# A change to a kernel

A Trainium2 kernel in raw Bass. Each change is traced through the code before it is run; then its result is given, and at the end why.

## The inputs

From the reference program:

~~~python
kernel_name = 'mk_prb_d1_jaxref_r4_a749c7'
~~~

The reference program's inputs, by name, type and shape:

~~~text
L0_attn_x: float32 [8, 512, 256]
L0_attn_Wq: float32 [256, 1024]
L0_attn_Wk: float32 [256, 1024]
L0_attn_Wv: float32 [256, 1024]
L0_attn_proj: float32 [64, 64]
L0_attn_Wo: float32 [1024, 256]
L0_attn_bo: float32 [256]
L0_ffn_g1: float32 [256]
L0_ffn_g2: float32 [256]
L0_ffn_wq: float32 [256, 256]
L0_ffn_wk: float32 [256, 64]
L0_ffn_wv: float32 [256, 64]
L0_ffn_wo: float32 [256, 256]
L0_ffn_gate: float32 [256, 4]
L0_ffn_w1: float32 [4, 256, 768]
L0_ffn_w2: float32 [4, 768, 256]
L0_ffn_w3: float32 [4, 256, 768]
~~~

## The kernel

This version passes the check below. Parts that the changes do not touch are left out, as marked.

~~~python
from contextlib import ExitStack
import concourse.bass as bass
from concourse import mybir
F32 = mybir.dt.float32
F32R = mybir.dt.float32r
BF16 = mybir.dt.bfloat16
ALU = mybir.AluOpType
ACT = mybir.ActivationFunctionType
AX = mybir.AxisListType.X
P = 128
B, S, D = 8, 512, 256
NJ = S // P
KT = D // P
# ... lines 14 to 16 left out
NH, NKV, HD = 16, 4, 16
NU = NH // 2
# ... lines 19 to 28 left out
NE, HID = 4, 768
NM = HID // P
NTOK = B * S
NN = NTOK // P
# ... lines 33 to 39 left out
class Steps:
    def __init__(self, sem, per):
        self.sem, self.per, self.b, self.k = sem, per, 0, 0
    def start(self, b):
        self.b, self.k = b, 0
    def link(self, eng, ins):
        self.k += 1
        assert self.k <= self.per, "more steps than counted"
        ins.then_inc(self.sem, 1)
        eng.wait_ge(self.sem, self.b * self.per + self.k)
    def end(self):
        assert self.k == self.per, (self.k, self.per)
def first(b):
    return isinstance(b, int) and b == 0
# ... lines 54 to 57 left out
def softmax_attention(nc, x, g1, wq, wk, wv, wo, ident_d, mask_d, cos_d, sin_d, qk_d, y2_d, y2_stored, ident, load_ahead, zero_ahead):
    x_v = x.rearrange("b (j p) d -> b p j d", p=P)
    y2_v = y2_d.rearrange("b (j p) d -> b p j d", p=P)
    qk_v = [d.rearrange("h (T p) t -> p T h t", p=P) for d in qk_d]
    with ExitStack() as ctx:
        def sb(name, shape, dt=F32):
            return ctx.enter_context(nc.sbuf_tensor(name, shape, dt))
        def sem(name):
            return ctx.enter_context(nc.semaphore(name))
        identb = sb("identb", [P, 2, P], BF16)
        maskb = sb("maskb", [P, 2, P], BF16)
        cos = sb("cos", [P, S])
        sin = sb("sin", [P, S])
        g1c = sb("g1c", [P, KT])
        WQ, WK, WV = 2 * D, 4 * 64, NKV * HD
# ... lines 73 to 78 stand in the diff
        vin = sb("vin", [P, 2, NJ])
        inv = sb("inv", [P, 2, NJ])
        vt = sb("vt", [P, NJ])
        sc = sb("sc", [P, NJ])
        mhalf = sb("mhalf", [P, 2 * NJ])
        xr = sb("xr", [P, NJ, D])
        xrT = [sb(f"xrT{i}", [P, KT, S], F32R) for i in range(2)]
        rc = sb("rc", [P, 3, S])
        rs = sb("rs", [P, 3, S])
        raw = rc[:, 0:KT, :]
        causal = sb("causal", [P, S])
        mask = causal[:, S - P:S]
        qk = sb("qk", [P, 2, 3, S], F32R)
        qs = [sb(f"qs{i}", [P, NU, S], F32R) for i in range(2)]
        kp = [sb(f"kp{i}", [P, 2, NKV, S], F32R) for i in range(2)]
        v32 = [sb(f"v32{i}", [P, NJ, NKV, 32]) for i in range(2)]
        vnew = sb("vnew", [P, NJ, NKV, HD])
        maxs = sb("maxs", [P, NJ, NH])
        negT = sb("negT", [NH, S], F32R)
        prob = sb("prob", [P, 2, 4, 1280])
        oT = sb("oT", [P, 2, S])
        rsum = sb("rsum", [P, NJ, 4])
        on2 = sb("on2", [P, NJ, D])
        o2T = [sb(f"o2T{i}", [P, KT, S], F32R) for i in range(2)]
        y2 = sb("y2", [P, NJ, D])
        ones = y2[0:1, 0:2, :].rearrange("p j d -> p (j d)").unsqueeze(1)
        ps = ctx.enter_context(nc.psum_tensor("ps", [P, 8, 512], F32))
        FRONT, MAXB, EXPB, PVB, TAILB = 0, 1, 4, 6, 7
# ... lines 107 to 116 stand in the diff
        roots_ready = sem("roots_ready")
        xr_ready = sem("xr_ready")
        ln_steps = Steps(sem("ln_step"), 7)
        front_psum = sem("front_psum")
        front_evac = sem("front_evac")
        front_hi = sem("front_hi")
# ... lines 123 to 129 stand in the diff
        max_psum = sem("max_psum")
        max_evac = sem("max_evac")
# ... lines 132 to 138 stand in the diff
        ot_recip = sem("ot_recip")
        ot_evac = sem("ot_evac")
        tail_psum = sem("tail_psum")
        tail_hi = sem("tail_hi")
        tail_evac = sem("tail_evac")
        NF, NM_, NX, NT = 9, 6 * NU, 5 * NU, 4
        STACKS = 1 + 2 * 3 + 2 * 3
# ... lines 146 to 152 left out
        def order(f, m, e, t):
            E = [("exp", u, k) for u in range(NU) for k in range(5)] if e is not None else []
            out, ready = [], []
            rows_at = (9, 10) if e is not None else (6, 7)
            front_at = [rows_at[1] + 2 + (7 * n // 2 if e is not None else 3 * n) + k for n in range(NF) for k in range(2)]
            def quad(n, last=""):
                return [("pv" + last, n, k) for k in range(len(PV_PIECES))] + [("ot" + last, n, 0)]
            def exp():
                if E:
                    _, u, k = E.pop(0)
                    while k == 0 and u % 2 == 0 and any(n <= u // 2 - 2 for _, n, _ in ready):
                        out.append(ready.pop(0))
# ... lines 165 to 170 stand in the diff
                if m is not None:
                    out.append(("max", i // 6, i % 6))
                if t is not None and e is not None and i in LAST_QUAD_AT:
                    out.append(quad(NQ - 1, "_last")[LAST_QUAD_AT.index(i)])
                if m is not None and i == VALUES_AT:
                    out.append(("values", 0, 0))
                if t is not None and i in TAIL_AT:
                    out.append(("tail", *divmod(TAIL_AT.index(i), 2)))
                if f is not None and i in rows_at:
                    out.append(("rows", 0, rows_at.index(i)))
                if i >= (EXP_FROM if m is not None else 3):
                    exp()
                if f is not None and i in front_at:
                    out.append(("front", *divmod(front_at.index(i), 2)))
                elif ready:
                    out.append(ready.pop(0))
                if len(ready) > 3:
                    out.append(ready.pop(0))
            while E:
                exp()
                if ready:
                    out.append(ready.pop(0))
            out += ready
            if m is not None:
                out.append(("shift", 0, 0))
# ... lines 196 to 198 left out
        def quad_batch(what, e, t, par):
            return (t, par) if what.endswith("_last") else (e, 1 - par)
        def front_bank(e, n):
            return ps[:, FRONT if e is not None or n % 2 == 0 else EXPB, :]
        def exp_banks(m):
# ... lines 204 to 209 stand in the diff
                    sp.dma_start(kp[1 - par][r:r + 1, a, :, :].bitcast(F32), ones.broadcast_to([1, NKV, S])).then_inc(ones_loaded[1 - par], 16)
            if f is not None:
                for i, T in enumerate(T_ORDER):
                    sp.wait_ge(parts_ready, 3 * f + 1 + i)
                    sp.dma_start(qk_v[1 - par][:, T, :, :], qk[:, :, T, :].bitcast(F32)).then_inc(parts_stored, 16)
                    if i == 1:
                        load_stacks(sp, f, e, par, 0)
# ... lines 217 to 219 left out
            if m is not None:
                sp.wait_ge(shift_evac, m + 1)
                for a in range(2):
                    r = 64 * a + SHIFT_ROW
                    sp.dma_start(qs[par][r:r + 1, :, :].bitcast(F32),
                                 negT[NU * a:NU * a + NU, :].bitcast(F32)).then_inc(shift_loaded, 16)
            if f is not None:
                load_stacks(sp, f, e, par, 1)
        def load_stacks(sp, f, e, par, half):
            q, k = qs[1 - par][:].bitcast(F32), kp[1 - par][:].bitcast(F32)
            us, gs = slice(4 * half, 4 * half + 4), slice(2 * half, 2 * half + 2)
# ... lines 231 to 245 stand in the diff
                    bank = front_bank(e, n)
                    if k:
                        pass
                    elif n and e is None:
                        if n > 1:
                            pe.wait_ge(front_evac, NF * f + (KT if n == KT else n - 1))
                        if n == KT and first(f):
                            pe.wait_ge(weights_ready, 2)
                    elif n:
                        pe.wait_ge(front_evac, NF * f + n)
                    elif m is not None:
                        if not first(m):
                            pe.wait_ge(shift_evac, m)
                        pe.wait_ge(front_evac, NF * f)
                    if n < KT:
                        pe.wait_ge(xr_ready, NJ * f + NJ)
                        for j in (2 * k, 2 * k + 1):
                            last = nc.tensor.transpose(bank[:, j * P:(j + 1) * P], xr[:, j, n * P:(n + 1) * P], ident[:])
                    elif n < 8:
                        T, rot = T_ORDER[(n - 2) // 2], n % 2
                        c = T * P + rot * D if T < 2 else WQ + rot * P
                        w = [wA[i][:, k, c:c + P] for i in range(2)]
                        last = mm3(nc, bank, w[0], w[1], xrT[0][:, k, :], xrT[1][:, k, :], k == 0, k == KT - 1)
                    else:
                        for j in (2 * k, 2 * k + 1):
                            for kt in range(KT):
                                l = [xrT[i][:, kt, j * P:(j + 1) * P] for i in range(2)]
                                w = [wA[i][:, kt, WQ + WK:] for i in range(2)]
                                last = mm3(nc, bank[:, j * WV:(j + 1) * WV], l[0], l[1], w[0], w[1],
                                           kt == 0, kt == KT - 1)
                    if k:
                        last.then_inc(front_psum, 1)
                elif what == "max":
                    j, heads = MUNITS[k]
                    i = 6 * n + k
# ... lines 281 to 287 stand in the diff
                    for x, a in enumerate(heads):
                        last = nc.tensor.matmul(ps[:, MAXB + i % 3, x * w:(x + 1) * w], qs[par][:, n, j * P:(j + 1) * P],
                                                kp[par][:, a, n // 2, 0:w], start=(x == 0), stop=(nh == 1))
                    if nh == 2:
                        diag = ps[:, MAXB + i % 3, 0:nh * w].rearrange("p (a k) -> p a k", k=w)[:, :, w - P:w]
                        last = nc.tensor.matmul(diag, identb[:, 0, :], maskb[:], start=False, stop=True)
                    last.then_inc(max_psum, 1)
                elif what == "shift":
                    pe.wait_ge(front_evac, NF * ((f if f is not None else B - 1) + 1))
                    if not first(m):
                        pe.wait_ge(shift_evac, m)
                    pe.wait_ge(max_evac, NM_ * (m + 1))
# ... lines 300 to 302 left out
                elif what == "exp":
# ... lines 304 to 310 left out
                    for a, kt in XUNITS[k]:
                        w = S - kt * P
                        nc.tensor.matmul(ps[:, banks[i % len(banks)], at:at + w], kp[1 - par][:, a, n // 2, kt * P:(kt + 1) * P],
                                         qs[1 - par][:, n, kt * P:], start=(at == 0), stop=False)
                        starts.append(at // P)
# ... lines 316 to 319 left out
                elif what in ("pv", "pv_last"):
                    b, vp = quad_batch(what, e, t, par)
# ... lines 322 to 327 left out
                    for i in PV_PIECES[k]:
                        w = S - i * P
                        for s in range(4):
                            last = nc.tensor.matmul(ps[32 * s:32 * s + 32, PVB, i * P:], v32[vp][:, i, n, :],
# ... lines 332 to 336 left out
                elif what in ("ot", "ot_last"):
                    b, _ = quad_batch(what, e, t, par)
# ... lines 339 to 361 left out
                                       wO[0][:, kt, :], wO[1][:, kt, :], kt == 0, kt == KT - 1)
                    if k:
                        last.then_inc(tail_psum, 1)
        def act_part(act, f, m, e, t, par):
            for what, n, k in order(f, m, e, t):
# ... lines 367 to 372 stand in the diff
                    q = n // 2
                    if n % 2 == 0 and k == 0 and not (first(e) and q < 2):
                        act.wait_ge(pv_done, NQ * e + q - 1)
                    s, banks = 2 * (n % 2), exp_banks(m)
# ... lines 377 to 383 left out
                    nc.scalar.activation(o, w, ACT.Exp, scale=HD ** -0.5).then_inc(exp_done, 1)
                elif what in ("pv", "pv_last") and k == len(PV_PIECES) - 1:
                    b, _ = quad_batch(what, e, t, par)
# ... lines 387 to 389 left out
                    nc.scalar.copy(oT[:, n % 2, :], ps[:, PVB, :]).then_inc(pv_evac, 1)
                elif what == "tail" and n < KT and k:
                    act.wait_ge(tail_psum, NT * t + n + 1)
                    nc.scalar.copy(o2T[0][:, n, :], ps[:, TAILB, :]).then_inc(tail_hi, 1)
        def dve_part(dve, f, m, e, t, par):
            for what, n, k in order(f, m, e, t):
# ... lines 396 to 402 stand in the diff
                    nc.vector.tensor_copy(v32[par][:, :, :, 0:HD], vnew[:]).then_inc(v_ready, 1)
                elif what == "stats" and k < 2:
                    if k == 0:
                        ln_steps.start(f)
                        dve.wait_ge(x_loaded, 16 * (f + 1))
                    for j in (2 * k, 2 * k + 1):
                        last = nc.vector.bn_stats(st[:, j, :], x_sb[:, j, :])
                    ln_steps.link(dve, last)
                    nc.vector.memset(sc[:, 0:1], 0.0)
                elif what == "stats":
                    for j in range(NJ - 1):
                        nc.vector.bn_aggr(mv[:, j, :], st[:, j, :])
                    ln_steps.link(dve, nc.vector.bn_aggr(mv[:, NJ - 1, :], st[:, NJ - 1, :]))
                    var = mv[:, :, 1:2].rearrange("p j o -> p (j o)")
                    ln_steps.link(dve, nc.vector.tensor_scalar(vin[:, 0, :], var, LN_EPS, None, ALU.add))
# ... lines 418 to 423 stand in the diff
                        ln_steps.link(dve, nc.vector.tensor_tensor(sc[:], inv[:, 0, :], inv[:, 1, :], ALU.mult))
                        ln_steps.end()
                    for j in (2 * k, 2 * k + 1):
# ... lines 427 to 433 stand in the diff
                        nc.vector.tensor_tensor(xrT[1][:, n, :], bank, xrT[0][:, n, :].bitcast(F32),
                                                ALU.subtract).then_inc(front_evac, 1)
                    elif n < 8:
                        T, rot = T_ORDER[(n - 2) // 2], n % 2
                        dve.wait_ge(front_psum, NF * f + n + 1)
# ... lines 439 to 442 left out
                    else:
                        dve.wait_ge(front_psum, NF * f + n + 1)
                        nc.vector.tensor_copy(vnew[:], bank[:, 0:NJ * WV].rearrange("p (j g c) -> p j g c", j=NJ, c=HD)
                                              ).then_inc(front_evac, 1)
                elif what == "max":
# ... lines 448 to 455 stand in the diff
                        last = nc.vector.tensor_reduce(maxs[:, j, n:n + NU + 1:NU], scores.rearrange("p (a k) -> p a k", k=w),
                                                       AX, ALU.max)
                    else:
                        c = heads[0] * NU + n
                        last = nc.vector.tensor_tensor_reduce(scores, scores, causal[:, S - w:S], 1.0, -3.0e38,
                                                              ALU.add, ALU.max, maxs[:, j, c:c + 1])
                    last.then_inc(max_evac, 1)
                elif what == "shift":
# ... lines 464 to 467 left out
                elif what in ("ot", "ot_last"):
                    b, _ = quad_batch(what, e, t, par)
                    dve.wait_ge(ot_psum, NQ * b + n + 1)
                    o = ps[:, TAILB, :].rearrange("p (j s c) -> p j s c", j=NJ, s=4)
                    nc.vector.reciprocal(rsum[:], o[:, :, :, HD]).then_inc(ot_recip, 1)
                    dve.wait_ge(ot_recip, NQ * b + n + 1)
                    nc.vector.tensor_tensor(on2[:, :, n * 64:(n + 1) * 64].rearrange("p j (s c) -> p j s c", s=4),
                                            o[:, :, :, 0:HD], rsum[:].unsqueeze(3).broadcast_to([P, NJ, 4, HD]),
                                            ALU.mult).then_inc(ot_evac, 1)
                elif what == "tail" and k:
# ... lines 478 to 481 left out
                    else:
                        dve.wait_ge(tail_psum, NT * t + n + 1)
                        if n == KT and not first(t):
                            dve.wait_ge(y2_stored, 16 * t)
                        j = 2 * (n - KT)
# ... lines 487 to 494 stand in the diff
            for c in range(2):
                nc.vector.tensor_copy(identb[:, c, :], ident[:])
                last = nc.vector.tensor_copy(maskb[:, c, :], mask)
            last.then_inc(weights_ready, 1)
            dve.wait_ge(weights_loaded, 16 * 4)
            for kt in range(KT):
                ins = nc.vector.tensor_scalar(raw[:, kt, 0:D + 2 * WV], raw[:, kt, 0:D + 2 * WV],
# ... lines 502 to 510 stand in the diff
                nc.vector.tensor_copy(hi[:, kt, 0:D], raw[:, kt, 0:D])
                nc.vector.tensor_copy(hi[:, kt, WQ + WK:], raw[:, kt, D + WV:D + 2 * WV])
                for src, at, n in ((qv, D, D), (kv, WQ + P, WV), (kv, WQ + P + WV, WV)):
                    dst = hi[:, kt, at:at + n].rearrange("p (h c) -> p h c", c=HD)
                    nc.vector.tensor_scalar(dst[:, :, 0:8], src[:, :, 8:16], -1.0, None, ALU.mult)
                    nc.vector.tensor_copy(dst[:, :, 8:16], src[:, :, 0:8])
# ... lines 517 to 522 stand in the diff
                kv = raw[:, kt, D:D + WV].rearrange("p (h c) -> p h c", c=HD)
                for src, at, n in ((raw[:, kt, 0:D], 0, D), (raw[:, kt, D:D + WV], WQ, WV),
                                   (raw[:, kt, D:D + WV], WQ + WV, WV), (raw[:, kt, D + WV:D + 2 * WV], WQ + WK, WV)):
                    nc.vector.tensor_tensor(lo[:, kt, at:at + n], src, h32[:, at:at + n], ALU.subtract)
                for src, at, n in ((qv, D, D), (kv, WQ + P, WV), (kv, WQ + P + WV, WV)):
                    dst = lo[:, kt, at:at + n].rearrange("p (h c) -> p h c", c=HD)
                    h = h32[:, at:at + n].rearrange("p (h c) -> p h c", c=HD)
                    nc.vector.scalar_tensor_tensor(out=dst[:, :, 0:8], in0=src[:, :, 8:16], scalar=-1.0, in1=h[:, :, 0:8],
                                                   op0=ALU.mult, op1=ALU.subtract)
                    nc.vector.tensor_tensor(dst[:, :, 8:16], src[:, :, 0:8], h[:, :, 8:16], ALU.subtract)
            nc.vector.tensor_tensor(wO[1][:], on2[:, 0:KT, :], wO[0][:].bitcast(F32), ALU.subtract).then_inc(weights_ready, 1)
# ... lines 534 to 555 stand in the diff
                if i == 0 and not first(f):
                    pool.wait_ge(parts_stored, 16 * 3 * f)
                parts_steps.link(pool, nc.gpsimd.tensor_tensor(qk[:, 0, T, :], rc[:, T, :], rs[:, T, :], ALU.add))
                parts_steps.link(pool, nc.gpsimd.tensor_tensor(rc[:, T, :], rc[:, T, :], rs[:, T, :], ALU.add))
                nc.gpsimd.tensor_tensor(qk[:, 1, T, :], rc[:, T, :], qk[:, 0, T, :].bitcast(F32),
                                        ALU.subtract).then_inc(parts_ready, 1)
            parts_steps.end()
        def program(eng, part):
# ... lines 564 to 567 left out
            for m in range(3, B - 1, 2):
                part(eng, m + 1, m, m - 1, m - 2, 1)
                part(eng, m + 2, m + 1, m, m - 1, 0)
            part(eng, None, B - 1, B - 2, B - 3, 1)
            part(eng, None, None, B - 1, B - 2, 0)
            part(eng, None, None, None, B - 1, 1)
        block = ctx.enter_context(nc.Block())
        @block.sync
        def _(sp):
# ... lines 577 to 579 left out
            sp.dma_start(raw[:, :, 0:D], wq.rearrange("(k p) n -> p k n", p=P)).then_inc(weights_loaded, 16)
            sp.dma_start(raw[:, :, D:D + WV], wk.rearrange("(k p) n -> p k n", p=P)).then_inc(weights_loaded, 16)
            sp.dma_start(raw[:, :, D + WV:D + 2 * WV], wv.rearrange("(k p) n -> p k n", p=P)).then_inc(weights_loaded, 16)
# ... lines 583 to 585 left out
            load_ahead(sp)
            program(sp, sync_part)
        @block.tensor
        def _(pe):
            pe.wait_ge(ident_loaded, 16 * 2)
# ... lines 591 to 601 stand in the diff
            zero_ahead()
            program(dve, dve_part)
def linear_attention(nc, x, wk, wv, wo, bo, sel_d, g2, gate, w1, w2, w3, route, y2_d, xf_d, w_d, out, ident, pblk, qs,
                     plan, ahead_loaded, y2_stored, z_stored, r1_stored, xf_stored, wh_stored, wl_stored):
    def tiles(ap):
        return ap.rearrange("b (j p) d -> b p j d", p=P)
    def rows(ap):
        return ap[0:NTOK, :].rearrange("(b j p) d -> b p j d", p=P, j=NJ)
    x_v, y2_v = tiles(x), tiles(y2_d)
    out_v, xf_v = rows(out), rows(xf_d)
    with ExitStack() as ctx:
        def sb(name, shape, dt=F32):
            return ctx.enter_context(nc.sbuf_tensor(name, shape, dt))
        def sem(name):
            return ctx.enter_context(nc.semaphore(name))
        bob = sb("bob", [P, D])
        mhalf = sb("mhalf2", [P, NJ])
        WQ, WK, WV = ([sb(f"{n}{i}", [P, KT, INNER], F32R) for i in range(2)] for n in ("WQ", "WK", "WV"))
# ... lines 620 to 628 left out
        xnT = [sb(f"xnT{i}", [P, KT, S], F32R) for i in range(2)]
        kf = sb("kf", [P, 2, INNER])
        va = sb("va", [P, 2, NP_, PW])
        rt = sb("rt", [P, 2 * KT * S])
# ... lines 633 to 649 left out
        qf = sb("qf", [P, NP_, S])
        rdT = sb("rdT", [P, S], F32R)
        NQR = 4
        kvf = qs[:, 0:2, :].rearrange("p a (q c) -> p (a q) c", c=P)
        rd, rh = qs[:, 3, :], qs[:, 2, :].bitcast(F32R)
        QS = [sb(f"QS{i}", [P, NP_, S], F32R) for i in range(2)]
        xfT = rt[:, 0:KT * S].rearrange("p (k t) -> p k t", k=KT)
        raw = rt[:, KT * S:KT * S + HID]
        rc = rt[:, KT * S:KT * S + R_IOTA]
# ... lines 659 to 670 left out
        sr, hi, lo = (piece(2 * NN).rearrange("p (n r) -> p n r", r=2) for _ in range(3))
# ... lines 672 to 704 left out
        zeros_ready = sem("zeros2_ready")
# ... lines 706 to 709 left out
        x_loaded = sem("x2_loaded")
# ... lines 711 to 714 left out
        ln_steps = Steps(sem("ln2_step"), 2)
# ... lines 716 to 749 left out
        n_steps = Steps(sem("norm3_step"), 3)
# ... lines 751 to 757 left out
        route_steps = Steps(sem("route_step"), 24)
# ... lines 759 to 768 left out
        plan_steps = Steps(sem("plan_step"), 3)
# ... lines 770 to 798 left out
        def out_bank(e, i):
            return YB if e < B - 1 else RING + i
        def pe_out(pe, e, j):
            if j == 0:
                pe.wait_ge(qs_lo, NP_ * (e + 1))
                pe.wait_ge(kw_lo, NKW * (e + 1))
                if e < B - 1:
                    pe.wait_ge(lg_ready, e + 2)
            elif j == 2 and e < B - 1:
# ... lines 808 to 821 left out
        def pe_part(pe, b, n):
            pe.wait_ge(ring_evac_dve, NRD * b + KT)
            for u in range(16):
                j, w, half = u // 4, (WK, WK, WV, WV)[u % 4], u % 2
                ring_free(pe, b, u)
                for kt in range(KT):
                    l = [xnT[i][:, kt, j * P:(j + 1) * P] for i in range(2)]
                    r = [w[i][:, kt, half * 512:(half + 1) * 512] for i in range(2)]
# ... lines 830 to 949 left out
        def pe_totals(pe):
            pe.wait_ge(tables_made, 2)
            pe.wait_ge(sel_ready, 1)
            pe.wait_ge(qs_ready, NP_ * (B - 1))
# ... lines 954 to 959 left out
        def pe_table(pe, c):
            if c == 0:
                pe.wait_ge(y_evac, 2 * (B - 1))
# ... lines 963 to 968 left out
        def act_turn(act, n):
            for kt in range(KT):
                act.wait_ge(ring_psum, NR * n + kt + 1)
                nc.scalar.copy(xnT[0][:, kt, :], ps[:, RING + kt, :]).then_inc(t_hi, 1)
        def act_high(act, e, p):
            act.wait_ge(qs_ready, NP_ * e + p + 1)
            nc.scalar.copy(QS[0][:, p, :], qs[:, p % NQR, :]).then_inc(qs_hi, 1)
        HIGH_BEFORE = ((), (), (0,), (1,), (2, 3, 4), (5,), (6, 7), ())
        def act_part(act, b, n):
            for j in range(NJ):
                if NJ * b + j >= 2:
                    act.wait_ge(kv_psum, NJ * b + j - 1)
                for h in range(2):
# ... lines 982 to 985 left out
                    nc.scalar.copy(va_heads[:, 8 * (j % 2) + 4 * h:8 * (j % 2) + 4 * h + 4, :, :],
# ... lines 987 to 993 left out
            if n is None:
# ... lines 995 to 997 left out
                nc.scalar.copy(TOT, ps[:, DB, 0:P]).then_inc(tot_ready, 1)
            act.wait_ge(kv_psum, NJ * (b + 1))
            for bank in range(3):
                m = min(3, NP_ - 3 * bank)
                for a in range(2):
                    r, c = slice(LD * a, LD * a + LD), LD * a
                    last = nc.scalar.copy(kvf[r, 3 * bank:3 * bank + m, c:c + LD],
# ... lines 1005 to 1007 left out
            for a in range(2):
                nc.scalar.copy(diagonal(KV[0], a), diagonal(kvt, a)).then_inc(kv_hi, 1)
            act_unit(act, 4 * b + 2)
            for i in range(NKW):
# ... lines 1012 to 1017 left out
                nc.scalar.copy(KW[0][:, 2 * i:2 * i + 2, :], ps[:, DB + i % 2, :].rearrange("p (a d) -> p a d", a=2)
                               ).then_inc(kw_hi, 1)
            act_unit(act, 4 * b + 3)
        def act_xf(act, b, kt):
# ... lines 1022 to 1024 left out
            nc.scalar.copy(xfT[:, kt, :], ps[:, YB, :]).then_inc(xt_evac, 1)
        def act_unit(act, k):
# ... lines 1027 to 1031 left out
            e, kind, half = k // 6, k % 6 // 2, k % 2
            if kind < 2:
                nc.scalar.activation(whi[:], raw, ACT.Copy, scale=g2c[:, half:half + 1])
                nc.scalar.activation(raw, raw, ACT.Copy, scale=g2c[:, half:half + 1]).then_inc(unit_hi, 1)
            else:
                nc.scalar.copy(whi[:], raw).then_inc(unit_hi, 1)
        def pool_unit(pool, k):
# ... lines 1039 to 1043 left out
            nc.gpsimd.tensor_tensor(wlo[:], raw, whi[:].bitcast(F32), ALU.subtract).then_inc(unit_lo, 1)
        def sync_raw(sp, k):
# ... lines 1046 to 1051 left out
            e, kind, half = k // 6, k % 6 // 2, k % 2
            src = w2[e, half * 3 * P:(half + 1) * 3 * P, :].rearrange("(m p) n -> p m n", p=P) if kind == 2 else \
                (w1, w3)[kind][e, half * P:(half + 1) * P, :]
            dst = raw.rearrange("p (m n) -> p m n", n=D) if kind == 2 else raw
            sp.dma_start(dst, src).then_inc(raw_loaded, 16)
        def sync_unit(sp, k):
            if k >= UNITS:
                return
            e, kind, half = k // 6, k % 6 // 2, k % 2
            for h, (t, ready, stored) in enumerate(((whi, unit_hi, wh_stored), (wlo, unit_lo, wl_stored))):
                sp.wait_ge(ready, k + 1)
                if kind == 2:
                    dst = w_d[e, :, W2_AT + (h * NM + 3 * half) * D:W2_AT + (h * NM + 3 * half + 3) * D]
                    sp.dma_start(dst, t[:].bitcast(F32)).then_inc(stored, 16)
                else:
                    at = (h * KT + half) * NC * 512
# ... lines 1068 to 1074 left out
        def act_rd(act, e):
            act.wait_ge(rd_ready, e + 1)
            nc.scalar.copy(rh, rd).then_inc(rd_hi, 1)
        wq_raw = qs[:].rearrange("p a n -> p (a n)").rearrange("p (k n) -> p k n", k=KT)
# ... lines 1079 to 1083 left out
        def dve_stats(dve, n):
            ln_steps.start(n)
            dve.wait_ge(x_loaded, 16 * (n + 1))
# ... lines 1087 to 1115 left out
        def dve_scale(dve, e, p):
# ... lines 1117 to 1119 left out
            nc.vector.tensor_tensor(qs[:, p % NQR, :], ps[:, DB + p % 2, :], qf[:, p, :], ALU.mult).then_inc(qs_ready, 1)
        SCALE_AFTER = ((), (), (), (0, 1, 2), (3,), (4, 5, 6), (7,), ())
        def dve_part(dve, b, n):
# ... lines 1123 to 1166 left out
            for bank in range(3):
                m = min(3, NP_ - 3 * bank)
                sums = ps[:, KVB + bank, 0:m * PW].rearrange("p (q c) -> p q c", c=PW)[:, :, LD:LD + 1]
                last = nc.vector.tensor_tensor(kss[:, 3 * bank:3 * bank + m, :], hm[:, 3 * bank:3 * bank + m, :],
                                               sums.broadcast_to([P, m, CT]), ALU.mult)
# ... lines 1172 to 1218 left out
        def dve_tables(dve):
# ... lines 1220 to 1227 left out
            nc.vector.tensor_copy(nv[:, :, :, 0], rc[:, R_ID:R_ID + NN].unsqueeze(2).broadcast_to([P, NN, 2])
                                  ).then_inc(tables_made, 1)
        def wide(ap):
            return ap.unsqueeze(2).broadcast_to([P, NN, NE])
        def dve_choose(dve):
            s = route_steps
            s.start(0)
            dve.wait_ge(lg_ready, B)
            dve.wait_ge(gate_psum, B)
# ... lines 1237 to 1243 left out
            for r in range(NE):
                if r:
                    last = nc.vector.tensor_tensor(over[:, :, 0:r, r], pr[:, :, r:r + 1].broadcast_to([P, NN, r]),
                                                   pr[:, :, 0:r], ALU.is_gt)
                if r < NE - 1:
                    k = NE - 1 - r
                    last = nc.vector.tensor_tensor(over[:, :, r + 1:NE, r], pr[:, :, r:r + 1].broadcast_to([P, NN, k]),
# ... lines 1251 to 1265 left out
        def dve_place(dve):
# ... lines 1267 to 1269 left out
            s.link(dve, nc.vector.tensor_tensor(full, counts.unsqueeze(2).broadcast_to([P, NE, NN]),
                                                rc[:, R_FULL:R_FULL + NN].unsqueeze(1).broadcast_to([P, NE, NN]), ALU.is_gt))
# ... lines 1272 to 1275 left out
            last = nc.vector.scalar_tensor_tensor(out=slot, in0=ts.unsqueeze(1).broadcast_to([P, NN, NE]), scalar=float(P),
# ... lines 1277 to 1283 left out
            s.link(dve, nc.vector.tensor_scalar(hi, sr, 0.5 - P / 2, 1.0 / P, ALU.add, ALU.mult))
            s.link(dve, nc.vector.tensor_scalar(hi, hi, MAGIC, None, ALU.add))
            s.link(dve, nc.vector.tensor_scalar(hi, hi, MAGIC, None, ALU.subtract))
            s.link(dve, nc.vector.scalar_tensor_tensor(out=lo, in0=hi, scalar=-float(P), in1=sr,
# ... lines 1288 to 1291 left out
        def dve_table(dve, c):
            i = c % 2
            if c == 0:
                dve.wait_ge(kv_psum, NJ * B)
# ... lines 1296 to 1299 left out
            nc.vector.tensor_tensor(eq, iota[:, 0:TILES].unsqueeze(1).broadcast_to([P, CH, TILES]),
                                    chunk(hi, c).unsqueeze(2).broadcast_to([P, CH, TILES]), ALU.is_equal).then_inc(eq_ready, 1)
            nc.vector.tensor_tensor(hot[i], iota.unsqueeze(1).broadcast_to([P, CH, P]),
                                    chunk(lo, c).unsqueeze(2).broadcast_to([P, CH, P]), ALU.is_equal).then_inc(tab_ready, 1)
            dve.wait_ge(eq_ready, c + 1)
            val = nv[:, c * CH // 2:(c + 1) * CH // 2, :, :].rearrange("p n r v -> p (n r) v")
            nc.vector.tensor_tensor(tab[i], eq.unsqueeze(2).broadcast_to([P, CH, 2, TILES]),
                                    val.unsqueeze(3).broadcast_to([P, CH, 2, TILES]), ALU.mult).then_inc(tab_ready, 1)
        def dve_plan(dve):
            s = plan_steps
            s.start(0)
            s.link(dve, nc.vector.tensor_tensor(before_t, iota[:, 0:TILES].unsqueeze(2).broadcast_to([P, TILES, 3]),
                                                ts[:, 1:NE].unsqueeze(1).broadcast_to([P, TILES, 3]), ALU.is_ge))
            s.link(dve, nc.vector.reduce_sum(ef, before_t, AX))
            dve.wait_ge(qs_lo, NP_ * B)
# ... lines 1315 to 1330 left out
        def dve_finish(dve, e):
# ... lines 1332 to 1338 left out
            for p in range(NP_ // 2, NP_):
                dve.wait_ge(qs_hi, NP_ * e + p + 1)
                nc.vector.tensor_tensor(QS[1][:, p, :], qs[:, p % NQR, :], QS[0][:, p, :].bitcast(F32),
# ... lines 1342 to 1348 left out
        def pool_rnorm(pool, b):
            pool.wait_ge(ms_ready, b + 1)
            nc.gpsimd.tensor_tensor(inv3[:], ms[:], mhalf[:], ALU.pow).then_inc(roots3_ready, 1)
            pool.wait_ge(roots3_ready, b + 1)
            pool.wait_ge(r1_stored, 16 * (b + 1))
            nc.gpsimd.tensor_tensor(r1[:], r1[:], inv3[:].unsqueeze(2).broadcast_to([P, NJ, D]), ALU.mult).then_inc(xf_ready, 1)
# ... lines 1355 to 1358 left out
        def pool_norm(pool, n):
            pool.wait_ge(stats_ready, n + 1)
            nc.gpsimd.tensor_tensor(inv[:], vin[:], mhalf[:], ALU.pow).then_inc(roots_ready, 1)
        def pool_bias(pool, b):
            pool.wait_ge(xb_loaded, 16 * (b + 1))
            nc.gpsimd.tensor_tensor(xb[:], xb[:], bob[:].unsqueeze(1).broadcast_to([P, NJ, D]),
                                    ALU.add).then_inc(xb_ready, 1)
        def pool_load(pool, n):
# ... lines 1367 to 1369 left out
            pool.dma_start(xn[:], x_v[n]).then_inc(x_loaded, 16)
# ... lines 1371 to 1388 left out
        def pool_low(pool, e, pairs):
            for p in pairs:
                pool.wait_ge(qs_hi, NP_ * e + p + 1)
                nc.gpsimd.tensor_tensor(QS[1][:, p, :], qs[:, p % NQR, :], QS[0][:, p, :].bitcast(F32),
# ... lines 1393 to 1404 left out
        def sync_part(sp, b, n):
# ... lines 1406 to 1418 left out
            sp.dma_start(xb[:], x_v[b]).then_inc(xb_loaded, 16)
# ... lines 1420 to 1423 left out
        def program(eng, part):
            for b in range(B - 1):
                part(eng, b, b + 1)
            part(eng, B - 1, None)
        block = ctx.enter_context(nc.Block())
        @block.sync
        def _(sp):
# ... lines 1431 to 1434 left out
            sp.wait_ge(y2_stored, 16 * B)
            sync_load(sp, 0)
            sp.dma_start(bob[:], bo.rearrange("(a d) -> a d", a=1).broadcast_to([P, D])).then_inc(bob_loaded, 16)
# ... lines 1438 to 1444 left out
        def _(pe):
# ... lines 1446 to 1469 left out
            pe.wait_ge(zeros_ready, 2)
            program(pe, pe_part)
            pe_finish(pe, B - 1)
        @block.scalar
        def _(act):
            for i, w in enumerate((WQ, WK)):
# ... lines 1476 to 1478 left out
                nc.scalar.copy(qf[:, 0:2, :], ps[:, 0:2, :]).then_inc(turned_copied, 1)
                if i:
                    act.wait_ge(wv_loaded, 16)
                    nc.scalar.copy(WV[0][:], va_k).then_inc(wv_hi_made, 1)
                act.wait_ge(folded, i + 1)
                for kt in range(KT):
                    nc.scalar.copy(w[0][:, kt, :].rearrange("p (b n) -> p b n", b=2),
# ... lines 1486 to 1488 left out
            nc.scalar.copy(WO[0][:], wo_raw).then_inc(wo_hi_made, 1)
            act.wait_ge(lo_made, 2)
            act.wait_ge(pool_lo_made, 1)
            act.wait_ge(zeros_ready, 2)
            act.wait_ge(gate_loaded, 16 * 2)
            program(act, act_part)
            act_finish(act, B - 1)
        @block.gpsimd
        def _(pool):
            nc.gpsimd.memset(mhalf[:], -0.5).then_inc(mhalf_ready, 1)
# ... lines 1499 to 1510 left out
            pool_low(pool, B - 1, range(NP_ // 2))
            pool_z(pool, B - 1)
        @block.vector
        def _(dve):
# ... lines 1515 to 1530 left out
            nc.vector.memset(hm[:], 0.0).then_inc(zeros_ready, 1)
            dve.wait_ge(zeros_ready, 1)
# ... lines 1533 to 1535 left out
            last.then_inc(zeros_ready, 1)
            dve.wait_ge(zeros_ready, 2)
# ... lines 1538 to 1560 left out
            dve_finish(dve, B - 1)
def experts(nc, ident, xf_d, w_d, out, plan, z_stored, r1_stored, xf_stored, wh_stored, wl_stored):
    idx, wts, eoff, need = plan
    with ExitStack() as ctx:
        def sb(name, shape, dt=F32):
            return ctx.enter_context(nc.sbuf_tensor(name, shape, dt))
        def sem(name):
            return ctx.enter_context(nc.semaphore(name))
# ... lines 1569 to 1574 left out
        NX, NY = 4, 3
# ... lines 1576 to 1687 left out
        def act_x(act, i):
# ... lines 1689 to 1691 left out
            nc.scalar.copy(xT[0][i % 2][:], ps[:, XB, 0:D].rearrange("p (k t) -> p k t", k=KT)).then_inc(x_hi, 1)
        def act_tiles(act):
            act_x(act, 0)
            for s in range(NS + 2):
# ... lines 1696 to 1701 left out
                if 1 <= s <= NS:
# ... lines 1703 to 1706 left out
                    nc.scalar.copy(hT[0][k % NHR][:], ps[:, TB + k % 2, 0:2 * P]).then_inc(h_hi, 1)
# ... lines 1708 to 1753 left out
        def _(pool):
            nc.gpsimd.memset(xt[NX - 1], 0.0).then_inc(pad_zero, 1)
            pool.wait_ge(xf_stored, 16 * B)
            pool.wait_ge(pad_stored, 16 * 2)
            pool.wait_ge(z_stored, 16 * B)
            pool.wait_ge(r1_stored, 16 * B)
# ... lines 1760 to 1772 left out
def build(nc, t, out):
    qk_d = [nc.dram_tensor(f"qk_scratch{i}", (2, 3 * P, S), F32).ap() for i in range(2)]
    y2_d = nc.dram_tensor("y2_scratch", (B, S, D), F32).ap()
    xf_d = nc.dram_tensor("xf_scratch", (NTOK + P, D), F32).ap()
    w_d = nc.dram_tensor("w_scratch", (NE, P, W2_AT + 2 * NM * D), F32).ap()
    with ExitStack() as ctx:
        ident, pblk, qs = (ctx.enter_context(nc.sbuf_tensor(name, shape, F32))
                           for name, shape in (("ident", [P, P]), ("pblk", [P, P]), ("qs", [P, 4, S])))
        plan = [qs[:, 0, i * 72:i * 72 + TILES].bitcast(dt) for i, dt in
                enumerate((mybir.dt.uint32, F32, mybir.dt.int32, mybir.dt.int32))]
        pblk_zero, ahead_loaded, y2_stored, z_stored, r1_stored, xf_stored, wh_stored, wl_stored = (
            ctx.enter_context(nc.semaphore(name)) for name in ("pblk_zero", "ahead_loaded", "y2_stored", "z_stored", "r1_stored",
                                                               "xf_stored", "wh_stored", "wl_stored"))
        def load_ahead(sp):
            sp.dma_start(qs[:].rearrange("p a n -> p (a n)").rearrange("p (k n) -> p k n", k=KT),
# ... lines 1788 to 1796 left out
        linear_attention(nc, t['L0_attn_x'], t['L0_attn_Wk'], t['L0_attn_Wv'], t['L0_attn_Wo'], t['L0_attn_bo'], t['sel'],
                         t['L0_ffn_g2'], t['L0_ffn_gate'], t['L0_ffn_w1'], t['L0_ffn_w2'], t['L0_ffn_w3'], t['route'],
                         y2_d, xf_d, w_d, out, ident, pblk, qs, plan, ahead_loaded,
                         y2_stored, z_stored, r1_stored, xf_stored, wh_stored, wl_stored)
        experts(nc, ident, xf_d, w_d, out, plan, z_stored, r1_stored, xf_stored, wh_stored, wl_stored)
def constants():
# ... lines 1803 to 1810 left out
    inv_freq = (np.float32(1.0) / np.float32(10000.0) ** (np.arange(0, HD, 2, dtype=np.float32) / np.float32(HD)))
    angle = (np.arange(S, dtype=np.float32)[:, None] * inv_freq.astype(np.float32)[None, :]).astype(np.float32)
    angle = np.tile(np.concatenate([angle, angle], axis=-1).T, (P // HD, 1))
# ... lines 1814 to 1831 left out
def kernel(**inputs):
# ... lines 1833 to 1843 left out
    return r.results[0]["out"][:NTOK].reshape(B, S, D)
~~~

## The check

Each version is built for the chip and then run in the instruction-level simulator with its race detector on. The run must end, and the outputs must be finite and agree with the reference within bounds. A version can fail by a data race, a semaphore race, a deadlock, NaN or inf, wrong values, a read of memory that it has not written, or a refusal by the build. The simulator fills memory that was never written with NaN and refuses most reads of bytes that still belong to an earlier tile.

## Change 1, to the kernel above

~~~diff
--- before.py
+++ after.py
@@ -73,6 +73,7 @@
         wA = [sb(f"wA{i}", [P, KT, WQ + WK + WV], F32R) for i in range(2)]
         wO = [sb(f"wO{i}", [P, KT, D], F32R) for i in range(2)]
         zrow = sb("zrow", [2, 1, S])
+        zcol = sb("zcol", [P, 1])
         x_sb = sb("x_sb", [P, NJ, D])
         st = sb("st", [P, NJ, 6])
         mv = sb("mv", [P, NJ, 2])
@@ -107,10 +108,11 @@
         ident_loaded = sem("ident_loaded")
         consts_loaded = sem("consts_loaded")
         weights_loaded = sem("weights_loaded")
-        pool_prep = Steps(sem("pool_prep_step"), 2)
+        pool_prep = Steps(sem("pool_prep_step"), 1)
         dve_prep = Steps(sem("dve_prep_step"), 2)
         weights_ready = sem("weights_ready")
         zeros_ready = sem("zeros_ready")
+        pool_ready = sem("pool_ready")
         ones_loaded = [sem(f"ones_loaded{i}") for i in range(2)]
         x_loaded = sem("x_loaded")
         stats_ready = sem("stats_ready")
@@ -123,7 +125,7 @@
         parts_ready = sem("parts_ready")
         parts_steps = Steps(sem("parts_step"), 6)
         parts_stored = sem("parts_stored")
-        stacked = [sem(f"stacked{i}") for i in range(2)]
+        stacked = [[sem(f"stacked{i}{h}") for h in range(2)] for i in range(2)]
         shift_psum = sem("shift_psum")
         shift_evac = sem("shift_evac")
         v_ready = sem("v_ready")
@@ -132,7 +134,6 @@
         shift_loaded = sem("shift_loaded")
         exp_psum = sem("exp_psum")
         exp_done = sem("exp_done")
-        causal_zero = sem("causal_zero")
         pv_done = sem("pv_done")
         pv_evac = sem("pv_evac")
         ot_psum = sem("ot_psum")
@@ -165,6 +166,12 @@
                     out.append(("exp", u, k))
                     if k == 2 and u and u % 2 == 0:
                         ready.extend(quad(u // 2 - 1))
+            if first(m):
+                out.append(("values", 0, 0))
+                out += [("stats", 0, k) for k in range(3)] + [("rows", 0, k) for k in range(2)]
+                out += [("front", n, k) for n in range(NF) for k in range(2)]
+                out += [("max", i // 6, i % 6) for i in range(NM_)]
+                return out + [("shift", 0, 0)]
             for i in range(NM_):
                 if f is not None and i in STATS_AT:
                     out.append(("stats", 0, STATS_AT.index(i)))
@@ -204,6 +211,7 @@
             return (EXPB, EXPB + 1) if m is not None else (EXPB, EXPB + 1, MAXB, MAXB + 1, MAXB + 2)
         def sync_part(sp, f, m, e, t, par):
             if f is not None and e is None:
+                sp.wait_ge(pool_ready, 2)
                 sp.wait_ge(zeros_ready, 2 - par)
                 for a in range(2):
                     r = 64 * a + SHIFT_ROW
@@ -231,15 +239,15 @@
             if e is not None:
                 sp.wait_ge(exp_psum, NX * e + NX // 2 * (half + 1))
             sp.dma_start(q[SHIFT_ROW:SHIFT_ROW + 65:64, us, :],
-                         zrow[:].broadcast_to([2, NU // 2, S])).then_inc(stacked[half], 16)
+                         zrow[:].broadcast_to([2, NU // 2, S])).then_inc(stacked[1 - par][half], 16)
             sp.wait_ge(parts_stored, 16 * (3 * f + 2 + half))
             for a in range(2):
                 for r, h in PARTS_Q:
                     src = qk_d[1 - par][h, 0:NH * HD, :].rearrange("(u a c) t -> a c u t", a=2, c=HD)
-                    sp.dma_start(q[64 * a + r:64 * a + r + HD, us, :], src[a][:, us, :]).then_inc(stacked[half], 16)
+                    sp.dma_start(q[64 * a + r:64 * a + r + HD, us, :], src[a][:, us, :]).then_inc(stacked[1 - par][half], 16)
                 for r, h in PARTS_K:
                     src = qk_d[1 - par][h, NH * HD:(NH + NKV) * HD, :].rearrange("(g c) t -> c g t", c=HD)
-                    sp.dma_start(k[64 * a + r:64 * a + r + HD, a, gs, :], src[:, gs, :]).then_inc(stacked[half], 16)
+                    sp.dma_start(k[64 * a + r:64 * a + r + HD, a, gs, :], src[:, gs, :]).then_inc(stacked[1 - par][half], 16)
         def pe_part(pe, f, m, e, t, par):
             for what, n, k in order(f, m, e, t):
                 if what == "front":
@@ -281,7 +289,7 @@
                     if i == 0 and isinstance(m, int) and m < 2:
                         pe.wait_ge(ones_loaded[par], 32)
                     if i % (6 * NU // 2) == 0:
-                        pe.wait_ge(stacked[i // (6 * NU // 2)], 16 * STACKS * (m + 1))
+                        pe.wait_ge(stacked[par][i // (6 * NU // 2)], 16 * STACKS * (m // 2 + 1))
                     if not (first(m) and i < 3):
                         pe.wait_ge(max_evac, NM_ * m + i - 2)
                     w, nh = (j + 1) * P, len(heads)
@@ -367,6 +375,8 @@
                 if what == "front" and n < KT and k:
                     act.wait_ge(front_psum, NF * f + n + 1)
                     nc.scalar.copy(xrT[0][:, n, :], front_bank(e, n)).then_inc(front_hi, 1)
+                    if first(f) and n == KT - 1:
+                        zero_stacks(1)
                 elif what == "exp":
                     i = 5 * n + k
                     act.wait_ge(exp_psum, NX * e + i + 1)
@@ -396,7 +406,7 @@
                 bank = front_bank(e, n)
                 if what == "values":
                     if first(m):
-                        dve.wait_ge(zeros_ready, 1)
+                        dve.wait_ge(pool_ready, 2)
                     if not (isinstance(m, int) and m < 2):
                         dve.wait_ge(pv_done, NQ * (m - 1))
                     dve.wait_ge(front_evac, NF * (m + 1))
@@ -418,6 +428,8 @@
                     ln_steps.link(dve, nc.vector.reciprocal(vt[:], vin[:, 0, :]))
                     ln_steps.link(dve, nc.vector.tensor_tensor(vt[:], vt[:], var, ALU.mult))
                     nc.vector.tensor_scalar(vin[:, 1, :], vt[:], RMS_EPS, None, ALU.add).then_inc(stats_ready, 1)
+                    if first(f):
+                        prepare_weights(dve)
                 elif what == "rows":
                     if k == 0:
                         dve.wait_ge(roots_ready, f + 1)
@@ -427,7 +439,7 @@
                         nc.vector.tensor_scalar(xr[:, j, :], x_sb[:, j, :], mv[:, j, 0:1], sc[:, j:j + 1],
                                                 ALU.subtract, ALU.mult).then_inc(xr_ready, 1)
                     if first(f) and k:
-                        prepare_weights(dve)
+                        split_weights()
                 elif what == "front" and k:
                     if n < KT:
                         dve.wait_ge(front_hi, KT * f + n + 1)
@@ -448,8 +460,6 @@
                     j, heads = MUNITS[k]
                     i = 6 * n + k
                     dve.wait_ge(max_psum, NM_ * m + i + 1)
-                    if first(m) and i == 0:
-                        dve.wait_ge(causal_zero, 1)
                     w = (j + 1) * P
                     scores = ps[:, MAXB + i % 3, 0:w * len(heads)]
                     if len(heads) == 2:
@@ -487,8 +497,8 @@
                         nc.vector.tensor_copy(y2[:, j:j + 2, :],
                                               ps[:, TAILB, :].rearrange("p (j d) -> p j d", j=2)).then_inc(tail_evac, 1)
         def zero_stacks(i):
-            nc.gpsimd.memset(qs[i][:].bitcast(F32), 0.0)
-            nc.gpsimd.memset(kp[i][:].bitcast(F32), 0.0).then_inc(zeros_ready, 1)
+            nc.scalar.copy(qs[i][:].rearrange("p u t -> p (u t)"), zcol[:].broadcast_to([P, NU * S]))
+            nc.scalar.copy(kp[i][:].rearrange("p a g t -> p (a g t)"), zcol[:].broadcast_to([P, 2 * NKV * S])).then_inc(zeros_ready, 1)
         def prepare_weights(dve):
             dve.wait_ge(ident_loaded, 16 * 2)
             dve.wait_ge(consts_loaded, 16 * 3)
@@ -502,9 +512,6 @@
                                               g1c[:, kt:kt + 1], None, ALU.mult)
             dve_prep.link(dve, ins)
             hi, lo = wA
-            q = raw[:, :, 0:D]
-            def halves(ap):
-                return ap.rearrange("p k (h c) -> p k h c", c=HD)
             for kt in range(KT):
                 qv = raw[:, kt, 0:D].rearrange("p (h c) -> p h c", c=HD)
                 kv = raw[:, kt, D:D + WV].rearrange("p (h c) -> p h c", c=HD)
@@ -517,6 +524,8 @@
                 for at in (WQ, WQ + WV):
                     nc.vector.tensor_copy(hi[:, kt, at:at + WV], raw[:, kt, D:D + WV])
             dve_prep.link(dve, nc.vector.tensor_copy(wO[0][:], on2[:, 0:KT, :]))
+        def split_weights():
+            hi, lo = wA
             for kt in range(KT):
                 h32 = hi[:, kt, :].bitcast(F32)
                 qv = raw[:, kt, 0:D].rearrange("p (h c) -> p h c", c=HD)
@@ -534,22 +543,12 @@
         def pool_part(pool, f, m, e, t, par):
             if f is None:
                 return
-            if not first(f):
-                pool.wait_ge(xr_ready, NJ * f)
-                pool.dma_start(x_sb[:], x_v[f]).then_inc(x_loaded, 16)
             pool.wait_ge(stats_ready, f + 1)
             nc.gpsimd.tensor_tensor(inv[:].rearrange("p a j -> p (a j)"), vin[:].rearrange("p a j -> p (a j)"),
                                     mhalf[:], ALU.pow).then_inc(roots_ready, 1)
-            if first(f):
-                nc.gpsimd.memset(causal[:, 0:S - P], 0.0).then_inc(causal_zero, 1)
-                nc.gpsimd.memset(ones, 1.0)
-                for i in range(2):
-                    nc.gpsimd.memset(v32[i][:], 0.0)
-                pool_prep.link(pool, nc.gpsimd.memset(zrow[:], 0.0))
-                for i in range(2):
-                    nc.gpsimd.memset(v32[i][:, :, :, HD:HD + 1], 1.0)
-                zero_stacks(0)
-                zero_stacks(1)
+            if f < B - 1:
+                pool.wait_ge(xr_ready, NJ * f + NJ)
+                pool.dma_start(x_sb[:], x_v[f + 1]).then_inc(x_loaded, 16)
             parts_steps.start(f)
             for i, T in enumerate(T_ORDER):
                 pool.wait_ge(front_evac, NF * f + 2 * i + 4)
@@ -591,11 +590,21 @@
             program(pe, pe_part)
         @block.scalar
         def _(act):
+            act.wait_ge(pool_ready, 1)
+            zero_stacks(0)
             program(act, act_part)
         @block.gpsimd
         def _(pool):
-            pool_prep.link(pool, nc.gpsimd.memset(mhalf[:], -0.5))
             pool.dma_start(x_sb[:], x_v[0]).then_inc(x_loaded, 16)
+            nc.gpsimd.memset(zcol[:], 0.0).then_inc(pool_ready, 1)
+            nc.gpsimd.memset(mhalf[:], -0.5)
+            for i in range(2):
+                nc.gpsimd.memset(v32[i][:], 0.0)
+            pool_prep.link(pool, nc.gpsimd.memset(causal[:, 0:S - P], 0.0))
+            for i in range(2):
+                nc.gpsimd.memset(v32[i][:, :, :, HD:HD + 1], 1.0)
+            nc.gpsimd.memset(ones, 1.0)
+            nc.gpsimd.memset(zrow[:], 0.0).then_inc(pool_ready, 1)
             program(pool, pool_part)
         @block.vector
         def _(dve):
~~~

### Trace

1. The hunks in order.
 - New SBUF tensor `zcol` [P,1].
 - `pool_prep` drops from 2 steps to 1; new semaphore `pool_ready`.
 - `stacked` becomes a 2×2 list, by batch parity and half.
 - `causal_zero` is removed, together with its wait.
 - `order` returns early for m=0: values, stats, rows, front, all max units, shift.
 - `sync_part` gains `sp.wait_ge(pool_ready, 2)`.
 - `load_stacks` increments `stacked[1 - par][half]`; PE waits on `stacked[par][...]` with `m // 2 + 1`.
 - ACT runs `zero_stacks(1)` after front n=1 of f=0, and `zero_stacks(0)` before its program. Zeroing becomes `nc.scalar.copy` from `zcol`.
 - DVE "values" waits for `pool_ready` 2.
 - `prepare_weights` moves after stats, and its second half becomes `split_weights`, after rows.
 - `pool_part` loads x for f+1 after the rows of f. The Pool memsets move to its preamble.

2. Space. Bytes per partition, adding up the printed tensors: identb to sin 5120; wA 13312; wO 4096; zrow 2048; x_sb 4096; small statistics 264; xr 4096; xrT 8192; rc and rs 12288; causal 2048; qk 12288; qs and kp 65536; v32 4096; vnew, maxs and negT 3328; prob 40960; oT, rsum and on2 8256; o2T 8192; y2 4096. That is 202312. The outer ident, pblk and qs add 9216, giving 211528. About 208 KiB is usable, or about 212,800, so about 1,300 bytes remain. `zcol` needs 4 bytes, 32 if padded. It fits.

3. `zcol` and its reader. Pool runs `nc.gpsimd.memset(zcol[:], 0.0).then_inc(pool_ready, 1)`; ACT runs `act.wait_ge(pool_ready, 1)` before `zero_stacks(0)`. The first possible increment is that memset's; the second is on a later instruction of the same engine. The copy's input is a [P,1] column with step 0 over 4096; its output `qs[i]` flattens to 8*512 = 4096 and `kp[i]` to 2*4*512 = 4096, both in F32R like `xrT[0]`, which ACT already writes. The Trainium skill's ScalarE page gives a 64K free-dim limit in SBUF. Legal and initialised.

4. Are the zeros in place before the stack DMAs? f=0 has par=1 (from `part(eng, m + 1, m, m - 1, m - 2, 1)` with m=3, par is the parity of m). SP waits `zeros_ready` 2-1 = 1, then writes `kp[0]` and later `qs[0]`. f=1 waits for 2, then writes `kp[1]` and `qs[1]`. ACT raises 1 in its preamble and 2 after front n=1 of f=0, always in that order. Each increment follows both copies on a queue that the skill describes as strict FIFO. ACT's second zeroing depends only on PE's front of f=0, so no cycle forms.

5. Pool preamble. Could the 1.0 column in `v32` be overtaken by its zeroing? `pool_prep.link(pool, nc.gpsimd.memset(causal...` comes after both zeroing memsets and waits for step 1, which matches `Steps(..., 1)`. That link also follows the memset of `mhalf`, so the later `ALU.pow` comes after a completed wait. `ones` and `zrow` come before the increment to 2. Readers: SP waits for `pool_ready` 2 before reading `ones` and `zrow`; DVE waits for 2 before its first `v32` write. All are covered.

6. Removed wait on `causal_zero`. DVE reads `causal` in single-head max units of m=0. In the new list `("values", 0, 0)` comes first, and its branch waits for `pool_ready` 2 on the same engine. The causal memset precedes that increment. `mask` is in the last 128 columns, loaded separately, and `prepare_weights` has waited for `ident_loaded`. Closed.

7. The new order for m=0, f=1, e and t None. DVE: "values" waits `front_evac` 9, which its own f=0 evacuations supply. It reads `vnew` before front n=8 of f=1 rewrites it. Then come stats and rows. Rows overwrite `xr`, whose f=0 transposes had finished because DVE waited for `front_hi`, itself after `front_psum`.
 PE: front n=0 waits `front_evac` 9, n=2 waits 11, and n=8 waits 9+7 = 16, alternating FRONT and EXPB. Max then uses banks 1 to 3: units 0 to 2 unguarded as before, unit 3 waits `max_evac` 1, unit 47 waits 45. Shift waits `front_evac` 18 and `max_evac` 48, both already owed earlier in DVE's list.
 ACT's copies follow the same list. SP waits for `shift_evac` only after the three part stores of f=1, which need front evacuations, and these now precede max. No cycle appears. Lines 196 to 198 are left out; what `order` prints for t None needs nothing beyond shift.

8. The `stacked` counts. Per half, f adds 13 increments of 16, or 208. f=0 goes to parity 0; m=0 waits for 16*13*1 = 208 there. f=1 goes to parity 1; m=1 has 1//2+1 = 1, so 208. m=2 waits 416 on parity 0, m=7 waits 832 on parity 1 (f=1, 3, 5, 7). Can f=2 DMAs meet the wait of m=0? `load_stacks` for f=2 waits for `exp_psum` of e=0, issued by PE after its max units of m=0. The two cannot mix. With one semaphore for both parities f=1 could have mixed into m=0; the split separates them.

9. x loads. The preamble loads x 0. In `pool_part(f)`, `pool.wait_ge(xr_ready, NJ * f + NJ)` precedes the load of `x_v[f + 1]`; for f=0 it is 4, for f=6 it is 28, and f=7 loads nothing. All reads of `x_sb` by bn_stats and rows of f are finished by then, and stats f+1 waits 16*(f+2). Only one load is in flight. `roots_ready` precedes `xr_ready`, so Pool's wait cannot block its own producer.

10. Split weights. `prepare_weights` runs after `stats_ready` is raised, links `dve_prep` twice, and leaves hi, wO[0] and scaled `raw` complete. `split_weights` defines its own `hi, lo`, `h32`, `qv` and `kv`; the deleted `q` and `halves` have no printed user. `raw` lies in `rc`; the first front result into `rc` comes after n=2, behind `split_weights` on DVE and behind PE's `weights_ready` 2. The two increments come from the maskb copy and the last wO[1] subtract, so PE's wait needs both. `ln_steps` keeps seven links, because `dve_prep` is a separate counter.

11. Could `ones`, which lies in `y2`, be overwritten before the DMAs read it? DVE writes `y2` in the tail of t=0, after `tail_psum`; PE waited for `ones_loaded` 32 at m=0 and m=1 before that. Closed.

12. Weighing. No fault was found. The riskiest new access is the stack DMAs into buffers now zeroed by ACT, closed by `sp.wait_ge(zeros_ready, 2 - par)`; next is the unguarded causal read, closed by the "values" wait coming first. Left-out lines could still hold a use of a changed name. The forecast is that it passes.

Verdict before the run: it passes the check (chance of passing: 86 in 100).

### Result

The version passed the check. It also gave the right result on a Trainium2 chip.

## Why change 1 passed

A near version failed with a semaphore race:

~~~text
SemaphoreRace: SP (I-111) increments semaphore 129:stacked0 from 208 to 224 and is not ordered after PE (I-562)'s wait for it >= 208, which can be met by SP (I-73) (incremented it to 16), SP (I-75) (incremented it to 32), SP (I-76) (incremented it to 48), SP (I-77) (incremented it to 64), SP (I-78) (incremented it to 80), SP (I-79) (incremented it to 96), SP (I-80) (incremented it to 112), SP (I-81) (incremented it to 128), SP (I-82) (incremented it to 144), SP (I-83) (incremented it to 160), SP (I-84) (incremented it to 176), SP (I-85) (incremented it to 192), SP (I-86) (incremented it to 208) and also by SP (I-75) (incremented it to 32), SP (I-76) (incremented it to 48), SP (I-77) (increme [cut]
~~~

From that version to this one:

~~~diff
--- before.py
+++ after.py
@@ -126,5 +126,5 @@
         parts_steps = Steps(sem("parts_step"), 6)
         parts_stored = sem("parts_stored")
-        stacked = [sem(f"stacked{i}") for i in range(2)]
+        stacked = [[sem(f"stacked{i}{h}") for h in range(2)] for i in range(2)]
         shift_psum = sem("shift_psum")
         shift_evac = sem("shift_evac")
@@ -240,13 +240,13 @@
                 sp.wait_ge(exp_psum, NX * e + NX // 2 * (half + 1))
             sp.dma_start(q[SHIFT_ROW:SHIFT_ROW + 65:64, us, :],
-                         zrow[:].broadcast_to([2, NU // 2, S])).then_inc(stacked[half], 16)
+                         zrow[:].broadcast_to([2, NU // 2, S])).then_inc(stacked[1 - par][half], 16)
             sp.wait_ge(parts_stored, 16 * (3 * f + 2 + half))
             for a in range(2):
                 for r, h in PARTS_Q:
                     src = qk_d[1 - par][h, 0:NH * HD, :].rearrange("(u a c) t -> a c u t", a=2, c=HD)
-                    sp.dma_start(q[64 * a + r:64 * a + r + HD, us, :], src[a][:, us, :]).then_inc(stacked[half], 16)
+                    sp.dma_start(q[64 * a + r:64 * a + r + HD, us, :], src[a][:, us, :]).then_inc(stacked[1 - par][half], 16)
                 for r, h in PARTS_K:
                     src = qk_d[1 - par][h, NH * HD:(NH + NKV) * HD, :].rearrange("(g c) t -> c g t", c=HD)
-                    sp.dma_start(k[64 * a + r:64 * a + r + HD, a, gs, :], src[:, gs, :]).then_inc(stacked[half], 16)
+                    sp.dma_start(k[64 * a + r:64 * a + r + HD, a, gs, :], src[:, gs, :]).then_inc(stacked[1 - par][half], 16)
         def pe_part(pe, f, m, e, t, par):
             for what, n, k in order(f, m, e, t):
@@ -290,5 +290,5 @@
                         pe.wait_ge(ones_loaded[par], 32)
                     if i % (6 * NU // 2) == 0:
-                        pe.wait_ge(stacked[i // (6 * NU // 2)], 16 * STACKS * (m + 1))
+                        pe.wait_ge(stacked[par][i // (6 * NU // 2)], 16 * STACKS * (m // 2 + 1))
                     if not (first(m) and i < 3):
                         pe.wait_ge(max_evac, NM_ * m + i - 2)
~~~

The easiest place to break was PE's wait on the `stacked` count for m=0. The early return in `order` puts every front of f=1 before the first max unit of m=0. PE therefore produces f=1's fronts before it reaches that wait. Behind those fronts `parts_ready` advances, and SP runs `load_stacks(sp, f, e, par, 0)` for f=1. There e is None, so the `exp_psum` wait is skipped.

With one semaphore per half, SP's zrow DMA of f=1 could then raise `stacked0` from 208 to 224 with nothing ordering it after PE's wait for 208 or after the increments that wait counted. The message shows exactly that increment, I-111 against I-562. The rule that an increment which a wait did not count must be ordered after that wait, or after the increments that the wait counted, comes from the check and the message.

`stacked[1 - par][half]` sends f=1's increments to parity 1, while m=0 waits on parity 0 for 16*13*(0//2+1) = 208. Parity 0 next rises for f=2, after `exp_psum` of e=0, which PE issues after m=0's max units.

In the kernel before the change, max unit 0 stood before f=1's fronts in PE's order, so its wait came first. Half 1 needs no such help: SP passes `sp.wait_ge(shift_evac, m + 1)` before `load_stacks(sp, f, e, par, 1)`, and PE's shift follows all of m=0's max units.

The trace in hindsight. The forecast was right. Step 8 decided it: it named the mixing of f=1 into m=0 under one semaphore, counted 13 increments of 16 as 208, and closed reuse of parity 0 through `exp_psum`. Thirteen matches the increments the message lists up to 208. Step 12 ranked the zeroed buffers as riskiest instead, although the near run failed at the count.

Step 7 passed over left-out lines 196 to 198 by assumption. Step 4 rested on ACT's FIFO for two copies under one increment. The pass settles that step 2's buffers fit and, for the simulator, the removed `causal_zero` wait of step 6; the correct chip run is separate evidence for that run only.

To carry over. When a reorder lets a later batch's producer run before an earlier batch's wait on a cumulative semaphore, check that each next increment is ordered after that wait or after the increments that it counted, or that alternate batches use separate semaphores with recounted thresholds.
